# A change to a kernel

A Trainium2 kernel in raw Bass. Each change is traced through the code before it is run; then its result is given, and at the end why.

## The inputs

From the reference program:

~~~python
kernel_name = 'mk_xattn_ffn_d2_seqx_r8_5f6793'
~~~

The reference program's inputs, by name, type and shape:

~~~text
x: float32 [2, 256, 512]
ctx_4096: float32 [2, 512, 512]
mask_BxSxS2_ff0: float32 [2, 256, 512]
L0_xattn_x1_scale: float32 [1]
L0_xattn_x1_zp: float32 [1]
L0_xattn_x2_scale: float32 [1]
L0_xattn_x2_zp: float32 [1]
L0_ffn_w_gate: float32 [1376, 512]
L0_ffn_w_up: float32 [1376, 512]
L0_ffn_w_down: float32 [512, 1376]
L1_xattn_wq: float32 [512, 4096]
L1_xattn_wk: float32 [512, 1024]
L1_xattn_wv: float32 [512, 1024]
L1_xattn_wo: float32 [4096, 512]
L1_ffn_gate_w: float32 [1376, 512]
L1_ffn_up_w: float32 [1376, 512]
L1_ffn_down_w: float32 [512, 1376]
L1_ffn_gate_scale: float32 []
L1_ffn_up_scale: float32 []
L1_ffn_down_scale: float32 []
~~~

## The kernel

This version passes the check below. Parts that the changes do not touch are left out, as marked.

~~~python
from contextlib import ExitStack
import numpy as np
import concourse.bass as bass
from concourse import mybir
ALU = mybir.AluOpType
ACT = mybir.ActivationFunctionType
AX = mybir.AxisListType
F32 = mybir.dt.float32
F32R = mybir.dt.float32r
BF16 = mybir.dt.bfloat16
FP8 = mybir.dt.float8e4
U32 = mybir.dt.uint32
U16 = mybir.dt.uint16
I32 = mybir.dt.int32
P = 128
BATCH, SEQ, D, CTX = 2, 256, 512, 512
TOK = BATCH * SEQ
NT = TOK // P
KD = D // P
CTOK = BATCH * CTX
NCT = CTOK // P
NH, NKV, DH = 32, 8, 128
INTER = 1376
NI = -(-INTER // P)
IPAD = NI * P
BLK = 32
NMX = 3 * NI
MXT = 4
NFULL = NMX // MXT
NCH = NFULL + 1
CH = MXT * D
ROW_BANKS = ([4, 5, 0, 1], [4, 5, 6, 7])
L0_AT = 4
EXP_MASK = 0x7F800000
ROUND = 1.5 * 2.0 ** 23
LIFT = 2.0 ** 22
FLOOR = 1.5 * 2.0 ** 20
HALF = 2 * D
NSLOT = 4
NUNIT = NH * BATCH // 2
NTILE = 4
BIG = 3.0e38
class Tally:
    def __init__(self, sem):
        self.sem, self.n = sem, 0
    def mark(self, instruction):
        instruction.then_inc(self.sem, 1)
        self.n += 1
def after(eng, sem, value):
    if isinstance(value, int) and value <= 0:
        return
    eng.wait_ge(sem, value)
def first_keys(g):
    return isinstance(g, int) and g == 0
def within(index, count):
    return not isinstance(index, int) or 0 <= index < count
def build(nc, x, ctx_rows, ctx_cols, mask, scalars, ident, rope_k, rope_q, mxw, mxw_last,
          wk, wv, wq, wo, gate_w, up_w, down_w, k_scr, v_scr, out):
    with ExitStack() as ctx:
        def sem(name):
            return ctx.enter_context(nc.semaphore(name))
        def sb(name, shape, dt, scope=ctx):
            return scope.enter_context(nc.sbuf_tensor(name, shape, dt))
        ps = ctx.enter_context(nc.psum_tensor("ps", [P, 8 * 512], F32))
        psb = ps[:].bitcast(BF16)
        def bank(n, cols=512):
            return ps[:, n * 512:n * 512 + cols]
        def query_bank(head):
            return bank(7 if isinstance(head, int) and head == 1 else 6)
        def bank16(n, cols):
            return psb[:, n * 1024:n * 1024 + cols]
        X = sb("X", [P, NT, D], F32)
        xhat = sb("xhat", [P, NT, D], F32)
# ... lines 74 to 83 left out
        with ExitStack() as a:
# ... lines 85 to 97 left out
            WT = sb("WT", [P, NMX, D], BF16, a)
# ... lines 99 to 198 left out
        def _(sp):
            def mx_load(i):
                after(sp, mx_free, 2 * (i - 1))
                if i == NFULL:
                    sp.dma_start(mx_raw[:, i % 2, 0:D], mxw_last).then_inc(mx_in[i % 2], 16)
                else:
                    sp.dma_start(mx_raw[:, i % 2], mxw[i]).then_inc(mx_in[i % 2], 16)
            def k_load(i):
                after(sp, k_sums, 2 * (i - 1))
                sp.dma_start(wk_sb[:, i % 2], wk[i]).then_inc(wk_in[i % 2], 16)
            def kv_store(i):
                for n in range(2):
                    sp.wait_ge(k_roped, 2 * i + n + 1)
                    slot = (2 * i + n) % NSLOT
                    sp.dma_start(k_scr[i, n], k_cos[:, slot]).then_inc(k_stored[slot], 16)
                for n in range(2):
                    sp.wait_ge(v_copied, 2 * i + n + 1)
                    slot = (2 * i + n) % NSLOT
                    sp.dma_start(v_scr[4 * n:4 * n + 4, :, i].rearrange("g p c -> p g c"),
                                 v_st[:, slot].rearrange("p (g c) -> p g c", g=4)).then_inc(v_stored[slot], 16)
# ... lines 219 to 242 left out
            def wq_load(h, par):
                if within(h, NH):
                    after(sp, wq_split, h - 1)
                    sp.dma_start(wq_raw[:, par], wq[bass.ds(h, 1)].rearrange("o p k c -> (o p) k c")).then_inc(wq_in[par], 16)
            def wo_load(h, par):
                if within(h, NH):
                    after(sp, wo_split, h - 1)
                    sp.dma_start(wo_raw[:, par], wo[bass.ds(h, 1)].rearrange("o p c -> (o p) c")).then_inc(wo_in[par], 16)
            def keys_load(g, b):
                if within(g, NKV):
                    after(sp, k_split, 2 * (g - 1) + b + 1)
                    sp.dma_start(kr[:, b], k_scr[bass.ds(g, 1), b].rearrange("o p c -> (o p) c")).then_inc(kr_in[b], 16)
            def values_load(g, b):
                if within(g, NKV):
                    after(sp, v_split, 2 * (g - 1) + b + 1)
                    sp.dma_start(vr[:, b], v_scr[bass.ds(g, 1), :, 4 * b:4 * b + 4].rearrange("o p t c -> (o p) t c")).then_inc(vr_in[b], 16)
            def unit(U, u, g):
                wq_load(U + 4, u % 2)
                wo_load(U, u % 2)
                if u == 1:
                    keys_load(g + 1, 0)
                if u == 2:
                    keys_load(g + 1, 1)
                    values_load(g + 1, 0)
                if u == 3:
                    values_load(g + 1, 1)
# ... lines 269 to 285 left out
            def ffn_load(c, p):
                if within(c, NI):
                    after(sp, fw_split, 2 * c - 2)
                    for m, w in enumerate((gate_w, up_w, down_w)):
                        sp.dma_start(ffn_raw[:, p, m], w[bass.ds(c, 1)].rearrange("o p c -> (o p) c")).then_inc(fw_in[p], 16)
# ... lines 291 to 303 left out
        def _(pe):
            mm = nc.tensor.matmul
            def turn_quantised():
                for t in range(NT):
                    for k in range(KD):
                        last = nc.tensor.transpose(bank16(6, 2048).rearrange("p (k c) -> p k c", k=KD)[:, k, t * P:(t + 1) * P],
                                                   q1[:, t, k * P:(k + 1) * P], idb[:])
                last.then_inc(q1_turned, 1)
            def attention0(b):
                pe.wait_ge(q2_ready, b + 1)
                if b == 0:
                    pe.wait_ge(k_roped, 2 * L0_AT)
                else:
                    pe.wait_ge(l0_done, 2)
                for t in range(2):
# ... lines 319 to 324 left out
            def mx_turn(i):
                pe.wait_ge(mx_ready, i + 1)
                for h in range(1 if i == NFULL else 2):
                    after(pe, mx_kept, 2 * (i - 1) + h + 1)
                    for t in range(1 if i == NFULL else 2):
                        for k in range(KD):
                            lo = t * D + k * P
                            last = nc.tensor.transpose(bank16(h, HALF)[:, lo:lo + P],
                                                       mx_w[:, i % 2, h * HALF + lo:h * HALF + lo + P], idb[:])
                    last.then_inc(mx_turned, 1)
            def keys(i):
                pe.wait_ge(wk_in[i % 2], 16 * (i // 2 + 1))
                for b in range(2):
                    if i == 0:
                        pe.wait_ge(ctxT_in[b], 16)
                    after(pe, k_roped, 2 * (i - 1) + b + 1)
                    for k in range(KD):
                        last = mm(bank(4 + b), wk_sb[:, i % 2, k], ctxT[:, k, b * CTX:(b + 1) * CTX], start=(k == 0), stop=(k == KD - 1))
                    last.then_inc(k_sums, 1)
            def values(i):
                for n in range(2):
                    if i == 0:
                        pe.wait_ge(wv_in[n], 16)
                    after(pe, v_copied, 2 * (i - 1) + n + 1)
                    for k in range(KD):
                        last = mm(bank(6 + n), ctxT[:, k, i * P:(i + 1) * P], wv_sb[:, k, n * 512:(n + 1) * 512], start=(k == 0), stop=(k == KD - 1))
                    last.then_inc(v_sums, 1)
# ... lines 352 to 377 left out
            def gate_up(t):
                for c, (lo, hi) in enumerate(slices):
                    n = 3 * t + c
                    after(pe, inter_ready, n - 1)
                    w = (hi - lo) * P
                    for m in range(2):
                        for k in range(KD):
                            last = mm(bank(4 + 2 * (n % 2) + m, w).rearrange("p (t c) -> p t c", c=P), q1T[:, k, t * P:(t + 1) * P],
                                      WT[:, m * NI + lo:m * NI + hi, k * P:(k + 1) * P], start=(k == 0), stop=(k == KD - 1))
                    last.then_inc(gu_sums, 1)
            def turn_inter(t):
                pe.wait_ge(intq_ready, t + 1)
                after(pe, intT_ready, t)
                for c in range(NI):
                    last = nc.tensor.transpose(bank16(0, IPAD)[:, c * P:(c + 1) * P], int_q[:, t % 2, c * P:(c + 1) * P], idb[:])
                last.then_inc(intq_turned, 1)
            def down(t):
                pe.wait_ge(intT_ready, t + 1)
                after(pe, ffn0_done, t - 1)
                for c in range(NI):
                    last = mm(bank(2 + t % 2), int_T[:, t % 2, c * P:(c + 1) * P], WT[:, 2 * NI + c], start=(c == 0), stop=(c == NI - 1))
                last.then_inc(down_sums, 1)
# ... lines 400 to 412 left out
            def turn_rows(turn, banks):
                for t in range(NT):
                    pe.wait_ge(ln_ready, 4 * turn + t + 1)
                    for k in range(KD):
                        last = nc.tensor.transpose(bank(banks[k])[:, t * P:(t + 1) * P], xhat[:, t, k * P:(k + 1) * P], idf[:])
                        if t == NT - 1:
                            last.then_inc(xh_turned, 1)
            def three(out_ap, left, right, first, final):
                mm(out_ap, left[0], right[0], start=first, stop=False)
                mm(out_ap, left[0], right[1], start=False, stop=False)
                return mm(out_ap, left[1], right[0], start=False, stop=final)
            turn_rows(2, ROW_BANKS[0])
            def score(U, u, j, g):
                if not within(U, NUNIT):
                    return
                b, n, pair, hh = u % 2, 4 * U + j, (u // 2) % 2, j // 2
                if u < 2 and j == 0:
                    pe.wait_ge(k_split, 2 * g + b + 1)
                if b == 0 and j % 2 == 0:
                    pe.wait_ge(q_split, U + hh + 1)
                after(pe, exps, n - 1)
                cols = slice(b * SEQ + (j % 2) * P, b * SEQ + (j % 2) * P + P)
                three(bank(j % 2), [qt[:, pair, hh, s, cols] for s in range(2)], [kt[:, s, b] for s in range(2)],
                      True, True).then_inc(scores, 1)
            def turn_probs(U, u, j):
                V, v, i = (U, u, j - 3) if j == 3 else (U - 1, (u - 1) % 4, j + 1)
                if not within(V, NUNIT):
                    return
                n = 4 * V + i
                pe.wait_ge(probs, n + 1)
                after(pe, p_split, n - 1)
                for k in range(4):
                    last = nc.tensor.transpose(bank(2 + i % 2)[:, k * P:(k + 1) * P], prob[:, i, k * P:(k + 1) * P], idf[:])
                last.then_inc(p_turned, 1)
            def weigh(U, u, j, g):
                V, v, k = (U - 1, (u - 1) % 4, 0) if j == 3 else (U - 2, (u - 2) % 4, j + 1)
                if not within(V, NUNIT):
                    return
                b = v % 2
                if k == 0:
                    pe.wait_ge(p_split, 4 * V + 4)
                    after(pe, o_split, V - 1)
                    if v < 2:
                        pe.wait_ge(v_split, 2 * (g if u > 0 else g - 1) + b + 1)
                last = three(bank(4 + v % 2), [vt[:, s, b, k] for s in range(2)], [pT[:, v % 2, s, k] for s in range(2)],
                             k == 0, k == 3)
                if k == 3:
                    last.then_inc(pv_sums, 1)
            def query(U, u, j):
                H, par = U + 3, (u + 1) % 2
                if not within(H, NH) or j == 0:
                    return
                if j == 1:
                    pe.wait_ge(wq_split, H + 1)
                    first = isinstance(H, int) and H <= 2
                    after(pe, q_cosed, H // 2 if first else H)
                steps = [(k, l, r) for k in range(KD) for l, r in ((0, 0), (0, 1), (1, 0))]
                for n in range(4 * j - 4, 4 * j):
                    k, l, r = steps[n]
                    if isinstance(H, int) and H == 0 and (l, r) == (0, 0):
                        pe.wait_ge(xtl_ready, k + 1)
                    last = mm(query_bank(H), wq_sb[:, par, l, k], xt[:, r, k], start=(n == 0), stop=(n == 11))
                if j == 3:
                    last.then_inc(q_sums, 1)
            def project(U, u, j):
                V, v = U - 3, (u - 3) % 4
                if not within(V, NUNIT):
                    return
                i, hh, pair = j // 2, j % 2, (v // 2) % 2
                if j == 0:
                    pe.wait_ge(o_split, V + 1)
                    if v % 2 == 0:
                        pe.wait_ge(wo_split, V + 2)
                if hh == 0:
                    after(pe, proj_added, 2 * V + i)
                last = three(bank(7), [oT[:, v % 2, s, hh * SEQ + i * P:hh * SEQ + (i + 1) * P] for s in range(2)],
                             [wo_sb[:, pair, hh, s] for s in range(2)], hh == 0, hh == 1)
                if hh == 1:
                    last.then_inc(proj_sums, 1)
            def unit(U, u, g):
                for j in range(4):
                    if j % 2 == 1:
                        project(U, u, j)
                    score(U, u, j, g)
                    turn_probs(U, u, j)
                    weigh(U, u, j, g)
                    query(U, u, j)
                    if j % 2 == 0:
                        project(U, u, j)
            for U in range(-3, 4):
                unit(U, U % 4, U // 4)
            with pe.Fori(1, NKV - 1) as g:
                for u in range(4):
                    unit(4 * g + u, u, g)
            for U in range(NUNIT - 4, NUNIT + 3):
                unit(U, U % 4, U // 4)
            pe.wait_ge(proj_added, 2 * NUNIT)
            turn_rows(3, ROW_BANKS[1])
            def gate_up1(c, p):
                pe.wait_ge(fw_split, 2 * c + 1)
                after(pe, int1_ready, c - 1)
                for m, done in ((0, g1_sums), (1, u1_sums)):
                    for k in range(KD):
                        if isinstance(c, int) and c == 0 and m == 0:
                            pe.wait_ge(xtl_ready, KD + k + 1)
                        last = three(bank(2 * m + p), [fw[:, p, m, s, k * P:(k + 1) * P] for s in range(2)],
                                     [xt_again[:, s, k] for s in range(2)], k == 0, k == KD - 1)
                    last.then_inc(done, 1)
            def down1(c, p):
                pe.wait_ge(fw_split, 2 * c + 2)
                pe.wait_ge(int1_split, c + 1)
                for t in range(NT):
                    last = three(bank(4 + t), [int1s[:, p, s, t * P:(t + 1) * P] for s in range(2)],
                                 [fw[:, p, 2, s] for s in range(2)], isinstance(c, int) and c == 0, isinstance(c, int) and c == NI - 1)
                    last.then_inc(d1_sums, 1)
            gate_up1(0, 0)
            gate_up1(1, 1)
            down1(0, 0)
            with pe.Fori(1, (NI - 1) // 2) as it:
                gate_up1(2 * it, 0)
                down1(2 * it - 1, 1)
                gate_up1(2 * it + 1, 1)
                down1(2 * it, 0)
            gate_up1(NI - 1, 0)
            down1(NI - 2, 1)
            down1(NI - 1, 0)
        @block.scalar
        def _(act):
            copy = nc.scalar.copy
            def keep_quantised(turn):
                act.wait_ge(q1_turned, turn + 1)
                copy(q1T[:].rearrange("p k c -> p (k c)"), bank16(6, 2048)).then_inc(q1T_ready, 1)
            def swap(i):
                for b in range(2):
                    act.wait_ge(k_sums, 2 * i + b + 1)
                    after(act, k_roped, 2 * (i - 1) + b + 1)
                    copy(k_swp[0:64, b], ps[64:128, (4 + b) * 512:(5 + b) * 512])
                    copy(k_swp[64:128, b], ps[0:64, (4 + b) * 512:(5 + b) * 512]).then_inc(k_swapped, 1)
            def copy_values(i):
                for n in range(2):
                    act.wait_ge(v_sums, 2 * i + n + 1)
                    slot = (2 * i + n) % NSLOT
                    after(act, v_stored[slot], 16 * (i // 2))
                    copy(v_st[:, slot], bank(6 + n)).then_inc(v_copied, 1)
            def mx_keep(i):
                for h in range(1 if i == NFULL else 2):
                    n = 1 if i == NFULL else 2
                    act.wait_ge(mx_turned, 2 * i + h + 1)
                    copy(WT[:, MXT * i + 2 * h:MXT * i + 2 * h + n].rearrange("p t c -> p (t c)"), bank16(h, n * D)).then_inc(mx_kept, 1)
            def mx_lift(i, h):
                n = D if i == NFULL else HALF
                act.wait_ge(mx_scaled, i + 1)
                after(act, mx_free, 2 * i + h)
                nc.scalar.activation(ps[:, 1024:1024 + n], mx_raw[:, i % 2, h * HALF:h * HALF + n], ACT.Abs, scale=LIFT).then_inc(mx_lifted, 1)
            def context_scale(b):
                rows = ctx_f[:, 4 * b:4 * b + 4].rearrange("p t d -> p (t d)")
                if b == 0:
                    act.wait_ge(ctx_in, 16)
                    act.wait_ge(scal_step, 8)
                nc.scalar.activation(rows, rows, ACT.Identity, bias=sc[:, 3:4], scale=sx[:, 1:2]).then_inc(q2_scaled, 1)
                act.wait_ge(q2_scaled, b + 1)
                nc.scalar.activation(rows, rows, ACT.Identity, bias=sx[:, 6:7]).then_inc(q2_rounded, 1)
            def context_keep(b):
                act.wait_ge(q2_clipped, b + 1)
                nc.scalar.activation(q2[:, 4 * b:4 * b + 4].rearrange("p t d -> p (t d)"), ctx_f[:, 4 * b:4 * b + 4].rearrange("p t d -> p (t d)"),
                                     ACT.Identity, bias=sx[:, 7:8]).then_inc(q2_ready, 1)
            swap(0)
            mx_lift(0, 0)
            for i in range(NFULL):
# ... lines 582 to 586 left out
                    mx_keep(i - 1)
                if i + 1 < NFULL:
                    swap(i + 1)
                else:
                    keep_quantised(1)
                mx_lift(i + 1, 0)
                if i == 0:
                    context_scale(0)
                if i == 1:
                    context_keep(0)
                    context_scale(1)
                if i == 2:
                    context_keep(1)
            widths = [512, 512, 384]
            def silu(t):
                for c, w in enumerate(widths):
                    n = 3 * t + c
                    act.wait_ge(gu_sums, n + 1)
                    after(act, inter_ready, n - 1)
                    nc.scalar.activation(silu0[:, n % 2, 0:w], bank(4 + 2 * (n % 2), w), ACT.Silu).then_inc(silu_ready, 1)
            def keep_inter(t):
                act.wait_ge(intq_turned, t + 1)
                after(act, down_sums, t - 1)
                copy(int_T[:, t % 2], bank16(0, IPAD)).then_inc(intT_ready, 1)
            silu(0)
            mx_keep(NFULL - 1)
            silu(1)
            mx_keep(NFULL)
            keep_inter(0)
            for t in range(2, NT):
                silu(t)
                keep_inter(t - 1)
            keep_inter(NT - 1)
            def rows_high(turn, dst):
                for k in range(KD):
                    act.wait_ge(xh_turned, 4 * turn + k + 1)
                    copy(dst[:, 0, k], bank(ROW_BANKS[turn][k])).then_inc(xth_ready, 1)
            act.wait_ge(kr_in[0], 16)
            copy(kt[:, 0, 0], kr[:, 0]).then_inc(kh_ready, 1)
            act.wait_ge(kr_in[1], 16)
            copy(kt[:, 0, 1], kr[:, 1]).then_inc(kh_ready, 1)
            nc.scalar.activation(rsum[:, 0:1], sc[:, 0:1], ACT.Exp, scale=0.0)
            rows_high(0, xt)
            def exponent(U, u, j):
                if not within(U, NUNIT):
                    return
                n = 4 * U + j
                act.wait_ge(rowmax, n + 1)
                after(act, p_turned, n - 3)
                after(act, probs, n - 3)
                nc.scalar.activation(prob[:, j], bank(j % 2), ACT.Exp, bias=nmax[:, j:j + 1], scale=-1.0,
                                     accum_out=rsum[:, j:j + 1]).then_inc(exps, 1)
            def probs_high(U, u, j):
                V, v, i = (U, u, j - 3) if j == 3 else (U - 1, (u - 1) % 4, j + 1)
                if not within(V, NUNIT):
                    return
                n = 4 * V + i
                act.wait_ge(p_turned, n + 1)
                if i == 0:
                    after(act, pv_sums, V - 1)
                copy(pT[:, v % 2, 0, :, i * P:(i + 1) * P], bank(2 + i % 2).rearrange("p (k c) -> p k c", k=4)).then_inc(ph_ready, 1)
            def unit(U, u, g):
                for j in range(4):
                    if j == 0 and within(U + 2, NH):
                        H = U + 2
                        act.wait_ge(q_sums, H + 1)
                        after(act, q_roped, H)
                        copy(q_swp[0:64], query_bank(H)[64:128])
                        copy(q_swp[64:128], query_bank(H)[0:64]).then_inc(q_swapped, 1)
                    if j == 3 and within(U - 2, NUNIT):
                        V = U - 2
                        act.wait_ge(pv_sums, V + 1)
                        after(act, proj_sums, 2 * V - 2)
                        copy(oT[:, u % 2, 0], bank(4 + u % 2)).then_inc(oh_ready, 1)
                    probs_high(U, u, j)
                    exponent(U, u, j)
                    if j == 2 and within(U + 2, NH):
                        H, par = U + 2, (u + 2) % 4
                        act.wait_ge(q_roped, H + 1)
                        after(act, scores, 4 * U - 4 if u % 2 == 0 else 4 * U)
                        copy(qt[:, par // 2, par % 2, 0], q_cos[:]).then_inc(qh_ready, 1)
                    if j == 1 and u == 3 and not first_keys(g + 1) and within(g + 1, NKV):
                        act.wait_ge(kr_in[0], 16 * (g + 2))
                        after(act, scores, 4 * U)
                        copy(kt[:, 0, 0], kr[:, 0]).then_inc(kh_ready, 1)
                    if j == 1 and u == 0 and not first_keys(g) and within(g, NKV):
                        act.wait_ge(kr_in[1], 16 * (g + 1))
                        after(act, scores, 4 * U)
                        copy(kt[:, 0, 1], kr[:, 1]).then_inc(kh_ready, 1)
                    if j == 3 and u < 2 and within(g, NKV):
                        act.wait_ge(vr_in[u], 16 * (g + 1))
                        after(act, pv_sums, U - 1)
                        copy(vt[:, 0, u], vr[:, u]).then_inc(vh_ready, 1)
            for U in range(-3, 4):
                unit(U, U % 4, U // 4)
            with act.Fori(1, NKV - 1) as g:
                for u in range(4):
                    unit(4 * g + u, u, g)
            for U in range(NUNIT - 4, NUNIT + 3):
                unit(U, U % 4, U // 4)
            def silu_slice(c, p):
                act.wait_ge(g1_sums, c + 1)
                after(act, int1_ready, c - 1)
                nc.scalar.activation(silu1[:, p], bank(p), ACT.Silu, scale=sc[:, 4:5]).then_inc(silu1_ready, 1)
            def inter_high(c, p):
                act.wait_ge(int1_ready, c + 1)
                after(act, u1_sums, c + 1)
                copy(int1s[:, p, 0], int1[:, p]).then_inc(int1h_ready, 1)
            rows_high(1, xt_again)
            silu_slice(0, 0)
            inter_high(0, 0)
            with act.Fori(1, (NI + 1) // 2) as it:
                silu_slice(2 * it - 1, 1)
                inter_high(2 * it - 1, 1)
                silu_slice(2 * it, 0)
                inter_high(2 * it, 0)
        @block.gpsimd
        def _(pool):
            tt = nc.gpsimd.tensor_tensor
            blocks = lambda ap: ap.rearrange("p (n b) -> p n b", b=BLK)
            over = lambda ap, n: ap.unsqueeze(2).to_broadcast([P, n, BLK])
            nc.gpsimd.memset(ones[:], 1.0).then_inc(consts_ready, 1)
            def width(i):
                return D if i == NFULL else CH
            def scale_in(i):
                pool.wait_ge(mx_scale, i + 1)
                n, p = width(i), i % 2
                tt(blocks(mx_raw[:, p, 0:n]), blocks(mx_raw[:, p, 0:n]), over(mx_r[:, p, 0:n // BLK], n // BLK), ALU.mult).then_inc(mx_scaled, 1)
            def scale_out(i):
                pool.wait_ge(mx_rounded, i + 1)
                after(pool, mx_turned, 2 * (i - 1))
                n, p = width(i), i % 2
                tt(blocks(mx_w[:, p, 0:n]), blocks(mx_q[:, p, 0:n]), over(mx_e[:, p, 0:n // BLK], n // BLK), ALU.mult).then_inc(mx_ready, 1)
            def fp6_out(dst, n, turn, done):
                pool.wait_ge(f6_clipped, turn + 1)
                tt(blocks(dst), blocks(f6c[:, 0:n]), over(f6_e[:, 0:n // BLK], n // BLK), ALU.mult).then_inc(done, 1)
            def key_sine(i):
                for b in range(2):
                    pool.wait_ge(k_swapped, 2 * i + b + 1)
                    tt(k_swp[:, b], k_swp[:, b], ropeK[:, 1], ALU.mult).then_inc(k_sined, 1)
            scale_in(0)
            pool.wait_ge(rk_in, 16)
            for i in range(NFULL):
                key_sine(i)
                scale_in(i + 1)
                scale_out(i)
                if i == L0_AT + 1:
                    fp6_out(q1[:].rearrange("p t d -> p (t d)"), NT * D, 0, q1_ready)
            scale_out(NFULL)
            for t in range(NT):
                after(pool, intq_turned, t - 1)
                fp6_out(int_q[:, t % 2], IPAD, t + 1, intq_ready)
            def split(high, low, raw, h_done, l_done, count):
                pool.sem_inc(pool_past_wait, 1)
                nc.gpsimd.tensor_scalar(high, raw, 1.0, 1.0, ALU.mult, ALU.mult).then_inc(h_done, 1)
                pool.wait_ge(h_done, count)
                tt(low, raw, high.bitcast(F32), ALU.subtract).then_inc(l_done, 1)
            def unit(U, u, g):
                for j in range(4):
                    V, v, i = (U, u, j - 1) if j else (U - 1, (u - 1) % 4, 3)
                    if within(V, NUNIT):
                        pool.wait_ge(inverse, 4 * V + i + 1)
                        pool.sem_inc(pool_past_wait, 1)
                        nc.gpsimd.tensor_scalar(prob[:, i], prob[:, i], rinv[:, i:i + 1], 1.0, ALU.mult, ALU.mult).then_inc(probs, 1)
                    if j == 0 and within(U + 2, NH):
                        pool.wait_ge(q_swapped, U + 3)
                        tt(q_swp[:].rearrange("p (b c) -> p b c", b=BATCH), q_swp[:].rearrange("p (b c) -> p b c", b=BATCH),
                           ropeQ[:, 1].unsqueeze(1).to_broadcast([P, BATCH, SEQ]), ALU.mult).then_inc(q_sined, 1)
                    if j == 1 and within(U + 4, NH):
                        H, par = U + 4, u
                        load = g * 2 + (u + 4) // 2 + 1
                        pool.wait_ge(wq_in[par % 2], 16 * load)
                        after(pool, q_sums, H - 1)
                        split(wq_sb[:, par % 2, 0], wq_sb[:, par % 2, 1], wq_raw[:, par % 2], wqh_ready, wq_split, H + 1)
                    if j == 2 and within(U - 1, NH):
                        H, par = U - 1, (u - 1) % 4
                        load = g * 2 + (u + 3) // 2 - 1
                        pool.wait_ge(wo_in[par % 2], 16 * load)
                        if u % 2 == 1:
                            after(pool, proj_sums, 2 * U - 6)
                        split(wo_sb[:, par // 2, par % 2, 0], wo_sb[:, par // 2, par % 2, 1], wo_raw[:, par % 2], woh_ready, wo_split, H + 1)
            pool.wait_ge(wq_in[0], 16)
            split(wq_sb[:, 0, 0], wq_sb[:, 0, 1], wq_raw[:, 0], wqh_ready, wq_split, 1)
            pool.wait_ge(rq_in, 16)
            for U in range(-3, 4):
                unit(U, U % 4, U // 4)
            with pool.Fori(1, NKV - 1) as g:
                for u in range(4):
                    unit(4 * g + u, u, g)
            for U in range(NUNIT - 4, NUNIT + 3):
                unit(U, U % 4, U // 4)
            def split_gate_up(c, p, turn):
                pool.wait_ge(fw_in[p], 48 * (turn + 1))
                after(pool, u1_sums, c - 1)
                pool.sem_inc(pool_past_wait, 1)
                for m in range(2):
                    nc.gpsimd.tensor_scalar(fw[:, p, m, 0], ffn_raw[:, p, m], 1.0, 1.0, ALU.mult, ALU.mult).then_inc(fwh_ready, 1)
                pool.wait_ge(fwh_ready, 3 * c + 2)
                tt(fw[:, p, 0:2, 1], ffn_raw[:, p, 0:2], fw[:, p, 0:2, 0].bitcast(F32), ALU.subtract).then_inc(fw_split, 1)
            def split_down(c, p):
                after(pool, d1_sums, NT * (c - 1))
                pool.sem_inc(pool_past_wait, 1)
                nc.gpsimd.tensor_scalar(fw[:, p, 2, 0], ffn_raw[:, p, 2], 1.0, 1.0, ALU.mult, ALU.mult).then_inc(fwh_ready, 1)
                pool.wait_ge(fwh_ready, 3 * c + 3)
                tt(fw[:, p, 2, 1], ffn_raw[:, p, 2], fw[:, p, 2, 0].bitcast(F32), ALU.subtract).then_inc(fw_split, 1)
            pool.wait_ge(pv_sums, NUNIT)
            split_gate_up(0, 0, 0)
            split_down(0, 0)
            split_gate_up(1, 1, 0)
            split_down(1, 1)
            with pool.Fori(1, (NI - 1) // 2) as it:
                for j in range(2):
                    split_gate_up(2 * it + j, j, it)
                    split_down(2 * it + j, j)
            split_gate_up(NI - 1, 0, (NI - 1) // 2)
            split_down(NI - 1, 0)
        @block.vector
        def _(dve):
            tt, ts, stt = nc.vector.tensor_tensor, nc.vector.tensor_scalar, nc.vector.scalar_tensor_tensor
            blocks = lambda ap: ap.rearrange("p (n b) -> p n b", b=BLK)
            over = lambda ap, n: ap.unsqueeze(2).to_broadcast([P, n, BLK])
            ln, scal, quant, f6s = Tally(ln_step), Tally(scal_step), Tally(quant_step), Tally(f6_step)
            def chain(tally, instruction):
                tally.mark(instruction)
                dve.wait_ge(tally.sem, tally.n)
            def row_stats(t):
                ln.mark(nc.vector.bn_stats(stats[:, t], X[:, t]))
            def normalise(lo, hi):
                dve.wait_ge(ln_step, ln.n)
                for t in range(lo, hi):
                    ln.mark(nc.vector.bn_aggr(meanvar[:, t], stats[:, t]))
# ... lines 818 to 827 left out
            def layernorm():
                for t in range(NT):
                    row_stats(t)
                normalise(0, NT)
            def rows(ap):
                return ap.rearrange("p t d -> p (t d)")
            def fake_quant(dst, src, inv, zero, done):
                chain(quant, ts(src, src, inv, zero, ALU.mult, ALU.add))
                chain(quant, ts(src, src, 0.0, 255.0, ALU.max, ALU.min))
                ts(dst, src, ROUND, ROUND + 128.0, ALU.add, ALU.subtract).then_inc(done, 1)
# ... lines 838 to 852 left out
            def clip_context(b):
                dve.wait_ge(q2_rounded, b + 1)
                rows_b = rows(ctx_f[:, 4 * b:4 * b + 4])
                ts(rows_b, rows_b, ROUND, ROUND + 255.0, ALU.max, ALU.min).then_inc(q2_clipped, 1)
            def sum_rows():
                dve.wait_ge(q1_ready, 1)
                chain(quant, nc.vector.tensor_reduce(rs1[:, 0], q1[:], AX.X, ALU.add))
                chain(quant, ts(rs1[:, 1], rs1[:, 0], sx[:, 3:4], None, ALU.mult))
            def attention0(b):
                dve.wait_ge(l0_sums, b + 1)
                chain(quant, ts(col[:], bank(6 + b), sx[:, 5:6], sx[:, 2:3], ALU.add, ALU.mult))
                for t in range(2 * b, 2 * b + 2):
                    quant.mark(stt(xhat[:, t], bank(4 + t % 2), rs1[:, 1, t:t + 1], col[:], ALU.add, ALU.add))
                dve.wait_ge(quant_step, quant.n)
                for t in range(2 * b, 2 * b + 2):
                    stt(X[:, t], xhat[:, t], sx[:, 4:5], X[:, t], ALU.mult, ALU.add).then_inc(l0_done, 1)
            def width(i):
                return D if i == NFULL else CH
            def mx_exponents(i):
                p, n = i % 2, width(i)
                m = n // BLK
                dve.wait_ge(mx_in[p], 16 * (i // 2 + 1))
                after(dve, mx_ready, i - 1)
                nc.vector.tensor_reduce(mx_amax[:, 0:m], blocks(mx_raw[:, p, 0:n]), AX.X, ALU.max, apply_absolute_value=True).then_inc(mxa_step, 1)
                dve.wait_ge(mxa_step, 2 * i + 1)
                ts(mx_e[:, p, 0:m].bitcast(U32), mx_amax[:, 0:m].bitcast(U32), EXP_MASK, 0x80000000, ALU.bitwise_and, ALU.bitwise_or).then_inc(mxa_step, 1)
                dve.wait_ge(mxa_step, 2 * i + 2)
                ts(mx_r[:, p, 0:m].bitcast(I32), mx_e[:, p, 0:m].bitcast(I32), -1.0, -(2.0 ** 24), ALU.mult, ALU.add).then_inc(mx_scale, 1)
            def mx_round(i, h):
                p, n = i % 2, D if i == NFULL else HALF
                v = mx_raw[:, p, h * HALF:h * HALF + n]
                lifted = psb[:, 2048:2048 + 2 * n].rearrange("p (n h) -> p n h", h=2)[:, :, 1]
                dve.wait_ge(mx_lifted, 2 * i + h + 1)
                stt(v, lifted, FLOOR, v, ALU.max, ALU.add).then_inc(mx_added, 1)
                dve.wait_ge(mx_added, 2 * i + h + 1)
                stt(mx_q[:, p, h * HALF:h * HALF + n], lifted, FLOOR, v, ALU.max, ALU.subtract).then_inc(mx_free, 1)
            def mx_clip(i):
                p, n = i % 2, width(i)
                dve.wait_ge(mx_free, 2 * i + (1 if i == NFULL else 2))
                ts(mx_q[:, p, 0:n], mx_q[:, p, 0:n], 1.5, -1.5, ALU.min, ALU.max).then_inc(mx_rounded, 1)
            def key_cosine(i):
                for b in range(2):
                    dve.wait_ge(k_swapped, 2 * i + b + 1)
                    tt(bank(4 + b), bank(4 + b), ropeK[:, 0], ALU.mult).then_inc(k_cosed, 1)
            def key_rotate(i, b):
                slot = (2 * i + b) % NSLOT
                dve.wait_ge(k_cosed, 2 * i + b + 1)
                dve.wait_ge(k_sined, 2 * i + b + 1)
                after(dve, k_stored[slot], 16 * (i // 2))
                tt(k_cos[:, slot], bank(4 + b), k_swp[:, b], ALU.add).then_inc(k_roped, 1)
            def fp6(src, n):
                m = n // BLK
                chain(f6s, nc.vector.tensor_reduce(f6_amax[:, 0:m], blocks(src), AX.X, ALU.max, apply_absolute_value=True))
                chain(f6s, ts(f6_amax[:, 0:m], f6_amax[:, 0:m], 2.0 ** -100, None, ALU.max))
                chain(f6s, ts(f6_amax[:, 0:m].bitcast(U32), f6_amax[:, 0:m].bitcast(U32), EXP_MASK, None, ALU.bitwise_and))
                chain(f6s, ts(f6_r[:, 0:m].bitcast(I32), f6_amax[:, 0:m].bitcast(I32), -1.0, float(0x7F000000), ALU.mult, ALU.add))
                chain(f6s, ts(f6_r[:, 0:m], f6_r[:, 0:m], 2.0 ** -4, None, ALU.mult))
                chain(f6s, tt(blocks(f6[:, 0:n]), blocks(src), over(f6_r[:, 0:m], m), ALU.mult, saturate=False))
            def fp6_clip(n, earlier):
                m = n // BLK
                for s, count in earlier:
                    after(dve, s, count)
                ts(f6_e[:, 0:m], f6_amax[:, 0:m], 2.0 ** 4, None, ALU.mult)
                ts(f6c[:, 0:n], f6[:, 0:n], 7.5 / 64, -7.5 / 64, ALU.min, ALU.max).then_inc(f6_clipped, 1)
# ... lines 917 to 923 left out
                mx_exponents(i + 1)
                key_rotate(i, 0)
                mx_round(i, 1)
                key_rotate(i, 1)
                mx_clip(i)
                if i == 1:
                    clip_context(0)
                    sum_rows()
                if i == 2:
                    clip_context(1)
                if i == L0_AT - 1:
                    attention0(0)
                    attention0(1)
                    dve.wait_ge(l0_done, NT)
                if i == L0_AT:
                    layernorm()
                if i == L0_AT + 1:
                    dve.wait_ge(ln_ready, 2 * NT)
                    fp6(rows(xhat[:]), NT * D)
                    fp6_clip(NT * D, [])
            mx_round(NFULL, 0)
            mx_clip(NFULL)
            bounds = [(0, 512), (512, 1024), (1024, IPAD)]
            def inter_products(t):
                for c, (lo, hi) in enumerate(bounds):
                    n = 3 * t + c
                    dve.wait_ge(silu_ready, n + 1)
                    tt(int0[:, lo:hi], silu0[:, n % 2, 0:hi - lo], bank(5 + 2 * (n % 2), hi - lo), ALU.mult).then_inc(inter_ready, 1)
            def inter_quantise(t):
                dve.wait_ge(inter_ready, 3 * t + 3)
                fp6(int0[:], IPAD)
                fp6_clip(IPAD, [(q1_ready, 2), (intq_ready, t)])
            def add_down(t):
                dve.wait_ge(down_sums, t + 1)
                tt(X[:, t], bank(2 + t % 2), X[:, t], ALU.add).then_inc(ffn0_done, 1)
            inter_products(0)
            inter_quantise(0)
            inter_products(1)
            inter_quantise(1)
            for t in range(2, NT):
                inter_products(t)
                inter_quantise(t)
                add_down(t - 2)
            add_down(NT - 2)
            dve.wait_ge(ffn0_done, NT - 1)
            for t in range(NT - 1):
                row_stats(t)
            normalise(0, NT - 1)
            add_down(NT - 1)
            dve.wait_ge(ffn0_done, NT)
            row_stats(NT - 1)
            normalise(NT - 1, NT)
            def rows_low(turn, dst):
                for k in range(KD):
                    dve.wait_ge(xth_ready, 4 * turn + k + 1)
                    tt(dst[:, 1, k], bank(ROW_BANKS[turn][k]), dst[:, 0, k].bitcast(F32), ALU.subtract).then_inc(xtl_ready, 1)
            rows_low(0, xt)
            for b in range(BATCH):
                dve.wait_ge(kh_ready, b + 1)
                tt(kt[:, 1, b], kr[:, b], kt[:, 0, b].bitcast(F32), ALU.subtract).then_inc(k_split, 1)
            dve.wait_ge(mask_in, 16)
            def unit(U, u, g):
                for j in range(4):
                    if j % 2 == 1 and within(U - 3, NUNIT):
                        V, v, i = U - 3, (u - 3) % 4, j // 2
                        dve.wait_ge(proj_sums, 2 * V + i + 1)
                        tile = 2 * (v % 2) + i
                        tt(X[:, tile], bank(7), X[:, tile], ALU.add).then_inc(proj_added, 1)
                        if isinstance(U, int) and U == NUNIT + 2 and i == 0:
                            dve.wait_ge(proj_added, 2 * NUNIT - 1)
                            for t in range(NT - 1):
                                row_stats(t)
                    if j == 3 and within(U - 2, NUNIT):
                        dve.wait_ge(oh_ready, U - 1)
                        tt(oT[:, u % 2, 1], bank(4 + u % 2), oT[:, u % 2, 0].bitcast(F32), ALU.subtract).then_inc(o_split, 1)
                    if within(U, NUNIT):
                        n = 4 * U + j
                        dve.wait_ge(scores, n + 1)
                        dve.sem_inc(dve_past_wait, 1)
                        nc.vector.tensor_tensor_reduce(out=bank(j % 2), in0=bank(j % 2), in1=mask_sb[:, 2 * (u % 2) + j % 2],
                                                       scale=-1.0, scalar=BIG, op0=ALU.add, op1=ALU.min,
                                                       accum_out=nmax[:, j:j + 1]).then_inc(rowmax, 1)
                    V, v, i = (U, u, j - 1) if j else (U - 1, (u - 1) % 4, 3)
                    if within(V, NUNIT):
                        dve.wait_ge(exps, 4 * V + i + 1)
                        nc.vector.reciprocal(rinv[:, i:i + 1], rsum[:, i:i + 1]).then_inc(inverse, 1)
                    if j == 0 and within(U + 2, NH):
                        H = U + 2
                        if isinstance(U, int) and H == 0:
                            dve.wait_ge(rq_in, 16)
                        dve.wait_ge(q_swapped, H + 1)
                        after(dve, q_split, H)
                        tt(q_cos[:].rearrange("p (b c) -> p b c", b=BATCH), query_bank(H).rearrange("p (b c) -> p b c", b=BATCH),
                           ropeQ[:, 0].unsqueeze(1).to_broadcast([P, BATCH, SEQ]), ALU.mult).then_inc(q_cosed, 1)
                    V, v, i = (U, u, j - 3) if j == 3 else (U - 1, (u - 1) % 4, j + 1)
                    if within(V, NUNIT):
                        dve.wait_ge(ph_ready, 4 * V + i + 1)
                        tt(pT[:, v % 2, 1, :, i * P:(i + 1) * P], bank(2 + i % 2).rearrange("p (k c) -> p k c", k=4),
                           pT[:, v % 2, 0, :, i * P:(i + 1) * P].bitcast(F32), ALU.subtract).then_inc(p_split, 1)
                    if j == 1 and within(U + 2, NH):
                        dve.wait_ge(q_sined, U + 3)
                        dve.wait_ge(q_cosed, U + 3)
                        tt(q_cos[:], q_cos[:], q_swp[:], ALU.add).then_inc(q_roped, 1)
                    if j == 2 and within(U + 2, NH):
                        par = (u + 2) % 4
                        dve.wait_ge(qh_ready, U + 3)
                        tt(qt[:, par // 2, par % 2, 1], q_cos[:], qt[:, par // 2, par % 2, 0].bitcast(F32), ALU.subtract).then_inc(q_split, 1)
                    if j == 2 and u in (3, 0) and not first_keys(g + 1 if u == 3 else g) and within(g + 1 if u == 3 else g, NKV):
                        b = 0 if u == 3 else 1
                        dve.wait_ge(kh_ready, 2 * (g + 1) + 1 if u == 3 else 2 * g + 2)
                        tt(kt[:, 1, b], kr[:, b], kt[:, 0, b].bitcast(F32), ALU.subtract).then_inc(k_split, 1)
                    if j == 0 and u in (1, 2) and within(g, NKV):
                        b = u - 1
                        dve.wait_ge(vh_ready, 2 * g + b + 1)
                        tt(vt[:, 1, b], vr[:, b], vt[:, 0, b].bitcast(F32), ALU.subtract).then_inc(v_split, 1)
            for U in range(-3, 4):
                unit(U, U % 4, U // 4)
            with dve.Fori(1, NKV - 1) as g:
                for u in range(4):
                    unit(4 * g + u, u, g)
            for U in range(NUNIT - 4, NUNIT + 3):
                unit(U, U % 4, U // 4)
            def inter1(c, p):
                dve.wait_ge(silu1_ready, c + 1)
                dve.wait_ge(u1_sums, c + 1)
                stt(int1[:, p], bank(2 + p), sc[:, 5:6], silu1[:, p], ALU.mult, ALU.mult).then_inc(int1_ready, 1)
                dve.wait_ge(int1h_ready, c + 1)
                tt(int1s[:, p, 1], int1[:, p], int1s[:, p, 0].bitcast(F32), ALU.subtract).then_inc(int1_split, 1)
            dve.wait_ge(proj_added, 2 * NUNIT)
            row_stats(NT - 1)
            normalise(0, NT)
            rows_low(1, xt_again)
            inter1(0, 0)
            with dve.Fori(1, (NI + 1) // 2) as it:
                inter1(2 * it - 1, 1)
                inter1(2 * it, 0)
            for t in range(NT):
                dve.wait_ge(d1_sums, NT * (NI - 1) + t + 1)
                stt(res[:, t], bank(4 + t), sc[:, 6:7], X[:, t], ALU.mult, ALU.add).then_inc(res_ready, 1)
def rope_tables(length, factor):
    inv = (1.0 / 10000.0 ** (np.arange(0, DH, 2, dtype=np.float32) / DH)).astype(np.float32)
    angle = np.arange(length, dtype=np.float32)[None, :] * inv[:, None]
    cos, sin = np.cos(angle), np.sin(angle)
    table = np.stack([np.concatenate([cos, cos]), np.concatenate([-sin, sin])], axis=1)
    return np.ascontiguousarray((table * factor).astype(np.float32))
def kernel(x, ctx_4096, mask_BxSxS2_ff0, L0_xattn_x1_scale, L0_xattn_x1_zp, L0_xattn_x2_scale, L0_xattn_x2_zp,
           L0_ffn_w_gate, L0_ffn_w_up, L0_ffn_w_down, L1_xattn_wq, L1_xattn_wk, L1_xattn_wv, L1_xattn_wo,
           L1_ffn_gate_w, L1_ffn_up_w, L1_ffn_down_w, L1_ffn_gate_scale, L1_ffn_up_scale, L1_ffn_down_scale):
    import concourse.bacc as bacc
    from concourse.bass_utils import run_bass_kernel_spmd
    arr = np.asarray
    def pad(w, rows):
        return np.concatenate([w, np.zeros((rows - w.shape[0], w.shape[1]), w.dtype)])
    def slices(w):
        k, n = w.shape
        return w.reshape(k // P, P, n // P, P).transpose(2, 1, 0, 3)
    ctx2 = arr(ctx_4096).reshape(CTOK, D)
    gate, up = pad(arr(L0_ffn_w_gate), IPAD), pad(arr(L0_ffn_w_up), IPAD)
    down = pad(arr(L0_ffn_w_down).T, IPAD).T
    down = down.reshape(KD, P, NI, P).transpose(2, 1, 0, 3).reshape(IPAD, D)
    tiles = np.concatenate([gate, up, down]).reshape(NMX, P, D)
    chunks = tiles[:NFULL * MXT].reshape(NFULL, MXT, P, D).transpose(0, 2, 1, 3).reshape(NFULL, P, CH)
    scalars = np.concatenate([arr(v).reshape(1) for v in (
        L0_xattn_x1_scale, L0_xattn_x1_zp, L0_xattn_x2_scale, L0_xattn_x2_zp,
        L1_ffn_gate_scale, L1_ffn_up_scale, L1_ffn_down_scale, L1_ffn_down_scale)])
    arrays = {
# ... lines 1090 to 1101 left out
        "wq": slices(arr(L1_xattn_wq)),
        "wo": arr(L1_xattn_wo).reshape(NH, DH, D),
        "gate_w": slices(pad(arr(L1_ffn_gate_w), IPAD).T).reshape(NI, P, D),
        "up_w": slices(pad(arr(L1_ffn_up_w), IPAD).T).reshape(NI, P, D),
# ... lines 1106 to 1109 left out
    args = [nc.dram_tensor(k, v.shape, mybir.dt.from_np(v.dtype), kind="ExternalInput").ap() for k, v in arrays.items()]
    k_scr = nc.dram_tensor("k_scr", (NKV, BATCH, P, CTX), F32, kind="Internal").ap()
    v_scr = nc.dram_tensor("v_scr", (NKV, P, NCT, DH), F32, kind="Internal").ap()
    out = nc.dram_tensor("out", (TOK, D), F32, kind="ExternalOutput").ap()
    build(nc, *args, k_scr, v_scr, out)
    result = run_bass_kernel_spmd(nc, [arrays], core_ids=[0])
    return result.results[0]["out"].reshape(BATCH, SEQ, D)
~~~

## The check

Each version is built for the chip and then run in the instruction-level simulator with its race detector on. The run must end, and the outputs must be finite and agree with the reference within bounds. A version can fail by a data race, a semaphore race, a deadlock, NaN or inf, wrong values, a read of memory that it has not written, or a refusal by the build. The simulator fills memory that was never written with NaN and refuses most reads of bytes that still belong to an earlier tile.

## Change 1, to the kernel above

~~~diff
--- before.py
+++ after.py
@@ -489,14 +489,23 @@
                              [wo_sb[:, pair, hh, s] for s in range(2)], hh == 0, hh == 1)
                 if hh == 1:
                     last.then_inc(proj_sums, 1)
+            def first(U):
+                return isinstance(U, int) and U == 0
             def unit(U, u, g):
                 for j in range(4):
                     if j % 2 == 1:
                         project(U, u, j)
                     score(U, u, j, g)
+                    if first(U) and j < 2:
+                        for part in range(3 * j // 2 + 1, 2 * j + 2):
+                            query(-1, 3, part)
                     turn_probs(U, u, j)
                     weigh(U, u, j, g)
-                    query(U, u, j)
+                    if first(U) and j == 3:
+                        for part in range(1, 4):
+                            query(U, u, part)
+                    elif not first(U) and (not isinstance(U, int) or U != -1):
+                        query(U, u, j)
                     if j % 2 == 0:
                         project(U, u, j)
             for U in range(-3, 4):
@@ -646,8 +655,9 @@
                     after(act, pv_sums, V - 1)
                 copy(pT[:, v % 2, 0, :, i * P:(i + 1) * P], bank(2 + i % 2).rearrange("p (k c) -> p k c", k=4)).then_inc(ph_ready, 1)
             def unit(U, u, g):
+                late = isinstance(U, int) and U == 0
                 for j in range(4):
-                    if j == 0 and within(U + 2, NH):
+                    if j == (2 if late else 0) and within(U + 2, NH):
                         H = U + 2
                         act.wait_ge(q_sums, H + 1)
                         after(act, q_roped, H)
@@ -660,7 +670,7 @@
                         copy(oT[:, u % 2, 0], bank(4 + u % 2)).then_inc(oh_ready, 1)
                     probs_high(U, u, j)
                     exponent(U, u, j)
-                    if j == 2 and within(U + 2, NH):
+                    if j == (3 if late else 2) and within(U + 2, NH):
                         H, par = U + 2, (u + 2) % 4
                         act.wait_ge(q_roped, H + 1)
                         after(act, scores, 4 * U - 4 if u % 2 == 0 else 4 * U)
@@ -742,17 +752,18 @@
                 pool.wait_ge(h_done, count)
                 tt(low, raw, high.bitcast(F32), ALU.subtract).then_inc(l_done, 1)
             def unit(U, u, g):
+                late = isinstance(U, int) and U == 0
                 for j in range(4):
                     V, v, i = (U, u, j - 1) if j else (U - 1, (u - 1) % 4, 3)
                     if within(V, NUNIT):
                         pool.wait_ge(inverse, 4 * V + i + 1)
                         pool.sem_inc(pool_past_wait, 1)
                         nc.gpsimd.tensor_scalar(prob[:, i], prob[:, i], rinv[:, i:i + 1], 1.0, ALU.mult, ALU.mult).then_inc(probs, 1)
-                    if j == 0 and within(U + 2, NH):
+                    if j == (2 if late else 0) and within(U + 2, NH):
                         pool.wait_ge(q_swapped, U + 3)
                         tt(q_swp[:].rearrange("p (b c) -> p b c", b=BATCH), q_swp[:].rearrange("p (b c) -> p b c", b=BATCH),
                            ropeQ[:, 1].unsqueeze(1).to_broadcast([P, BATCH, SEQ]), ALU.mult).then_inc(q_sined, 1)
-                    if j == 1 and within(U + 4, NH):
+                    if j == (2 if late else 1) and within(U + 4, NH):
                         H, par = U + 4, u
                         load = g * 2 + (u + 4) // 2 + 1
                         pool.wait_ge(wq_in[par % 2], 16 * load)
@@ -983,6 +994,7 @@
                 tt(kt[:, 1, b], kr[:, b], kt[:, 0, b].bitcast(F32), ALU.subtract).then_inc(k_split, 1)
             dve.wait_ge(mask_in, 16)
             def unit(U, u, g):
+                late = isinstance(U, int) and U == 0
                 for j in range(4):
                     if j % 2 == 1 and within(U - 3, NUNIT):
                         V, v, i = U - 3, (u - 3) % 4, j // 2
@@ -1007,7 +1019,7 @@
                     if within(V, NUNIT):
                         dve.wait_ge(exps, 4 * V + i + 1)
                         nc.vector.reciprocal(rinv[:, i:i + 1], rsum[:, i:i + 1]).then_inc(inverse, 1)
-                    if j == 0 and within(U + 2, NH):
+                    if j == (2 if late else 0) and within(U + 2, NH):
                         H = U + 2
                         if isinstance(U, int) and H == 0:
                             dve.wait_ge(rq_in, 16)
@@ -1020,11 +1032,11 @@
                         dve.wait_ge(ph_ready, 4 * V + i + 1)
                         tt(pT[:, v % 2, 1, :, i * P:(i + 1) * P], bank(2 + i % 2).rearrange("p (k c) -> p k c", k=4),
                            pT[:, v % 2, 0, :, i * P:(i + 1) * P].bitcast(F32), ALU.subtract).then_inc(p_split, 1)
-                    if j == 1 and within(U + 2, NH):
+                    if j == (2 if late else 1) and within(U + 2, NH):
                         dve.wait_ge(q_sined, U + 3)
                         dve.wait_ge(q_cosed, U + 3)
                         tt(q_cos[:], q_cos[:], q_swp[:], ALU.add).then_inc(q_roped, 1)
-                    if j == 2 and within(U + 2, NH):
+                    if j == (3 if late else 2) and within(U + 2, NH):
                         par = (u + 2) % 4
                         dve.wait_ge(qh_ready, U + 3)
                         tt(qt[:, par // 2, par % 2, 1], q_cos[:], qt[:, par // 2, par % 2, 0].bitcast(F32), ALU.subtract).then_inc(q_split, 1)
~~~

### Trace

1. The diff, hunk by hunk.
- PE `unit`: `query(-1, ...)` (head 2, bank 6) leaves unit -1. It is issued in unit 0 after `score` at j=0,1. Head 3's three parts move to j=3 of unit 0. Touches `q_cosed`, `wq_split`, `q_sums`, `wq_sb`.
- ACT hunk 1: in unit 0 the `q_swp` copies for head 2 move from j=0 to j=2 (`q_sums`, `q_roped`, `q_swapped`, bank 6).
- ACT hunk 2: the `qt` high copy moves from j=2 to j=3 (`q_roped`, `scores`, `qh_ready`).
- Pool: the sine multiply moves from j=0 to j=2, and the `wq` split of head 4 from j=1 to j=2 (`q_sined`, `wq_split`, `wq_sb[:, 0]`).
- DVE: the cosine moves from j=0 to 2, the rope add from 1 to 2, the low `qt` from 2 to 3 (`q_cos`, `q_cosed`, `q_roped`, `q_split`).

2. Parts of head 2. For j=0 the range is `range(1, 2)`, giving part 1. For j=1 it is `range(2, 4)`, giving parts 2 and 3. With U=-1, u=3: H=2, par=0, the parity the original call had. Steps n=0..11 are all issued, `start` at n=0, `q_sums` reaches 3 at part 3. The `score` matmuls in between write bank 1, so their start flags leave bank 6's bits alone. Head 3 (u=0, par=1) issues parts 1..3 in order. Units -3, -2 and the loop units with symbolic U take the `elif` and call `query` as before.

3. PE order in unit 0. j=0: score n=0 (`k_split>=1`, `q_split>=1`), then head 2 part 1 (`wq_split>=3`, `q_cosed>=1`). j=1: score n=1, parts 2 and 3. j=2: score n=2 (`q_split>=2`, `exps>=1`). j=3: score n=3 (`exps>=2`), `turn_probs` n=0 (`probs>=1`), head 3 (`wq_split>=4`, `q_cosed>=3`). `weigh` and `project` have negative V and return. `wq_split` 3 and 4 come from Pool units -2 and -1, which wait on `q_sums>=1` and `>=2`, from PE units -3 and -2. `q_split` 1 and 2 come from DVE units -2 and -1. None of these depends on unit 0.

4. Can the late chain deadlock? ACT, Pool and DVE in unit 0:
- ACT: exponent 0, exponent 1 (`rowmax` 1, 2); j=2: swap (`q_sums>=3`, `q_roped>=2`), exponent 2 (`rowmax>=3`); j=3: `probs_high` n=0 (`p_turned>=1`), exponent 3 (`rowmax>=4`), `qt` copy (`q_roped>=3`; `scores` value -4 is skipped).
- Pool: j=1 probs 0 (`inverse>=1`); j=2 probs 1 (`inverse>=2`), sine (`q_swapped>=3`), split head 4 (`q_sums>=3`); j=3 probs 2 (`inverse>=3`).
- DVE: j=0 rowmax 1; j=1 rowmax 2, inverse 1; j=2 rowmax 3 (`scores>=3`), inverse 2, cosine (`q_swapped>=3`, `q_split>=2`), rope add (`q_sined>=3`, `q_cosed>=3`); j=3 rowmax 4, inverse 3, `p_split` (`ph_ready>=1`), low `qt` (`qh_ready>=3`).
A feasible order: scores 1, 2, `q_sums` 3, exps 1, 2, score 3, swap, rowmax 3, inverse 2, cosine, Pool probs 1 and sine, rope add. PE score n=3 needs only `exps>=2`, `turn_probs` only `probs>=1`, and head 3 only `wq_split>=4` (step 3) and `q_cosed>=3`, the last set before DVE j=3. ACT j=3 then gets `p_turned` 1, `rowmax` 4 and `q_roped` 3. DVE j=3 gets `exps` 3, `ph_ready` 1 and `qh_ready` 3. No cycle forms.

5. Unit 1 and on. PE unit 1: score n=4 needs `exps>=3` and `k_split>=2`; head 4 needs `wq_split>=5` (Pool unit 0, j=2) and `q_cosed>=4`. DVE unit 1 j=0 needs `q_swapped>=4` and `q_split>=3`; ACT unit 1 j=0 needs `q_sums>=4`, given at the end of PE unit 0. PE unit 2 needs `q_split>=3`, given at DVE unit 0 j=3. The DVE `v_split` at unit 1 j=0 waits on `vh_ready>=1`, from ACT unit 0 j=3, after the `qt` copy, which is reachable by step 4. No increment was added or removed and each semaphore keeps its order of heads on its one producing engine, so the loop trips g=1..6 and units 28..34 see the original counts.

6. Bank 6: can head 2's matmuls overwrite it under a reader? Head 0 used bank 6. Its readers are the ACT swap and the DVE cosine, and the cosine waits on `q_swapped>=1`. `after(pe, q_cosed, H // 2 ...)` gives 1 for H=2, which covers both. Head 1 sits in bank 7. Head 3 waits on `q_cosed>=3`, after the cosine of head 2, itself after `q_swapped>=3`, so ACT and DVE never share bank 6 at once. The Trainium skill, "PSUM — Partial Sum Buffer", states that two engines on one bank and quadrant collide even as readers; these two waits keep them apart.

7. `wq_sb[:, 0]`. Head 2 reads it later now. Pool overwrites it for head 4 only after `after(pool, q_sums, H - 1)` = 3, the increment on head 2's last matmul. The Trainium skill, "TensorE: Matmul & The Clock Gate", states matmuls complete in program order, so the last increment covers all twelve. `wq_sb[:, 1]`: head 3 reads until `q_sums` 4, and the split of head 5 in Pool unit 1 waits on exactly 4. `wq_raw[:, 0]` is reloaded for head 6 after `wq_split>=5`, which follows the moved split.

8. `q_swp`. ACT writes head 2 after `q_roped>=2`, the add that last read head 1's copy, itself after `q_sined>=2`. Pool scales after `q_swapped>=3`; DVE adds after `q_sined>=3`. Head 3's write waits on `q_roped>=3`. The chain is whole.

9. `q_cos`. The cosine and the add are now both in j=2 on DVE, with nothing between them, since V=-1 skips `p_split`. Is the read stale? The Trainium skill, "VectorE: DVE Perf Modes", warns that consecutive DVE ops need a semaphore for read-after-write. `dve.wait_ge(q_cosed, U + 3)` supplies it. The cosine of head 2 waits on `q_split>=2`, which follows `qh_ready>=2`, so both readers of head 1 are done. Head 3's cosine waits on `q_split>=3`, covering the low op just before it in unit 0.

10. `qt[:, 1, 0]` for head 2 (par=2). Units 0 and 1 read pair 0 only, so the j=3 writes touch nothing being scored. The first read is unit 2, behind `q_split>=3`; unit 3 follows in PE order. The low op reads the high half after `qh_ready>=3`.

11. Other neighbours. On Pool the sine now sits between the `prob` scale and the `wq` split, all on different buffers. On ACT the `qt` copy sits between exponent 3 and the `vt` copy, again disjoint. Banks 0 and 1 keep `after(pe, exps, n - 1)`. No buffer, operand kind or PSUM bank is new. The SP driver loop is left out; the printed `wq_load` and `wo_load` waits are on splits that step 4 shows reachable without later loads.

12. Weighing. No deadlock, count change or unordered access was found. The riskiest new access is head 3's twelve matmuls into bank 6 right behind the late swap and cosine of head 2, closed by `after(pe, q_cosed, H // 2 if first else H)` with value 3. Next is the adjacent `q_cos` write and read, closed by `dve.wait_ge(q_cosed, U + 3)`. The version is expected to pass.

Verdict before the run: it passes the check (chance of passing: 90 in 100).

### Result

The version passed the check. It also gave the right result on a Trainium2 chip.

## Why change 1 passed

A near version deadlocked:

~~~text
DeadlockException: Deadlock detected!
simulate(): machine quiescent with 20 timeline(s) still parked — deadlock:
  core 0 I-1045: parked on SemWait { wait: SyncWait { sync_type: semaphore, id: 186, ant_name: Some("q_cosed"), wait_mode: sem_ge_imm, wait_value: Some(3), wait_reg: None }, receive_overhead_ns: 29 }
  core 0 I-185: parked on SemWait { wait: SyncWait { sync_type: semaphore, id: 178, ant_name: Some("wq_split"), wait_mode: sem_ge_imm, wait_value: Some(5), wait_reg: None }, receive_overhead_ns: 0 }
[cut]
~~~

From that version to this one:

~~~diff
--- before.py
+++ after.py
@@ -502,5 +502,8 @@
                     turn_probs(U, u, j)
                     weigh(U, u, j, g)
-                    if not isinstance(U, int) or U != -1:
+                    if first(U) and j == 3:
+                        for part in range(1, 4):
+                            query(U, u, part)
+                    elif not first(U) and (not isinstance(U, int) or U != -1):
                         query(U, u, j)
                     if j % 2 == 0:
~~~

The change delays head 2's query into unit 0, so its `q_cosed` increment (value 3) now comes at DVE's j=2. That step first waits on `scores>=3` for the row maximum, and PE issues score n=2 only at its own j=2.

The fragile place is head 3's first part. With H=3, `after(pe, q_cosed, H // 2 if first else H)` waits for 3. In the near version, `if not isinstance(U, int) or U != -1: query(U, u, j)` left that part at j=1 of unit 0, ahead of score n=2. PE then waited for the cosine, while DVE waited for a score that PE had not issued. The message shows I-1045 parked on `q_cosed` with value 3, which is this PE wait: the only other printed wait for that value, `dve.wait_ge(q_cosed, U + 3)`, comes after DVE's own cosine. I-185, parked on `wq_split` 5, is likely `wq_load` for head 6. It stands behind Pool's j=2, which needs `inverse>=2`, and DVE gives that only after the same `scores>=3` wait.

`if first(U) and j == 3:` moves all three parts of head 3 behind scores n=2 and n=3 and `turn_probs`, none of which needs anything from head 3. The rule comes from the code: an engine must not wait on a count whose producer needs a later instruction of that same engine. In the original, the cosine came at DVE's j=0 and needed from PE's unit 0 only `scores>=1`.

The trace in hindsight. Steps 3 and 4 decided it: they listed the main waits of PE, ACT, Pool and DVE in unit 0 and showed `q_cosed` 3 arriving after `scores` 3 and before PE's wait at j=3, the very cycle the near version closed. Step 11 rested partly on the left-out SP driver loop, and it cited step 4 for the `wo_load` waits although step 4 lists no `wo_split`; the pass settles that no load ordering there blocks the moved `wq_split` 5. The race checks of steps 6 to 9 on bank 6, `wq_sb`, `q_swp` and `q_cos` are borne out by the race detector finding nothing.

To carry over. When a stage of a hand-synchronised pipeline is moved later on its consumer engines, list every wait on that stage's semaphores and check that the waiting engine has already issued everything the moved producer needs first.
